# A change to a kernel

A Trainium2 kernel in raw Bass. Each change is traced through the code before it is run; then its result is given, and at the end why.

## The inputs

From the reference program:

~~~python
kernel_name = 'mk_gnn_resnorm_d1_gnn_r8_fbd0d4'
_drawn_inputs = setup_inputs
def setup_inputs(seed: int=0):
    np.random.seed(seed)
    _w = jnp.asarray
    def _rec_inputs():
        import jax
        import jax.numpy as jnp
        _gk = jax.random.key(seed)
        x = -0.0002117 + 1 * jax.random.normal(jax.random.fold_in(_gk, 1), (1250, 1024), jnp.float32)
        src = jax.random.randint(jax.random.fold_in(_gk, 2), (40000,), 0, 1250, jnp.int32)
        dst = jnp.minimum((1250 * jax.random.uniform(jax.random.fold_in(_gk, 3), (40000,)) ** 2.0).astype(jnp.int32), 9999)
        _o = jnp.argsort(dst, stable=True)
        src = src[_o]
        dst = dst[_o]
        return (x, src, dst)
    x, src, dst = _rec_inputs()
    def _L0_gnn_setup():
        import jax, jax.numpy as jnp
        import numpy as np
        N_NODES = 3125
        N_EDGES = 50000
        D = 1024
        def _sage_layer(h, edge_src, edge_dst, deg_inv, W_self, W_neigh, b):
            msg = h[edge_src]
            agg = jax.ops.segment_sum(msg, edge_dst, num_segments=h.shape[0])
            mean = agg * deg_inv[:, None]
            return h @ W_self + mean @ W_neigh + b
        key = jax.random.key(seed)
        ks = jax.random.split(key, 8)
        s = 1.0 / np.sqrt(D)
        return {'x': jax.random.normal(ks[0], (N_NODES, D), dtype=jnp.float32), 'edge_src': jax.random.randint(ks[1], (N_EDGES,), 0, N_NODES, dtype=jnp.int32), 'edge_dst': jax.random.randint(ks[2], (N_EDGES,), 0, N_NODES, dtype=jnp.int32), 'W_self0': jax.random.normal(ks[3], (D, D), dtype=jnp.float32) * s, 'W_neigh0': jax.random.normal(ks[4], (D, D), dtype=jnp.float32) * s, 'b0': jnp.zeros((D,), dtype=jnp.float32), 'W_self1': jax.random.normal(ks[5], (D, D), dtype=jnp.float32) * s, 'W_neigh1': jax.random.normal(ks[6], (D, D), dtype=jnp.float32) * s, 'b1': jnp.zeros((D,), dtype=jnp.float32)}
    _L0_gnn_all = _L0_gnn_setup()
    _L0_gnn_in = {k: v for k, v in _L0_gnn_all.items() if k in ('W_self0', 'W_neigh0', 'b0', 'W_self1', 'W_neigh1', 'b1')}
    del _L0_gnn_all
    return {'x': x, 'src': src, 'dst': dst, 'L0_gnn_W_self0': _L0_gnn_in['W_self0'], 'L0_gnn_W_neigh0': _L0_gnn_in['W_neigh0'], 'L0_gnn_b0': _L0_gnn_in['b0'], 'L0_gnn_W_self1': _L0_gnn_in['W_self1'], 'L0_gnn_W_neigh1': _L0_gnn_in['W_neigh1'], 'L0_gnn_b1': _L0_gnn_in['b1']}
def setup_inputs(seed=0):
    import zlib
    import numpy as np
    out = dict(_drawn_inputs(seed))
    spreads = {'L0_gnn_b0': (0.0, 0.1), 'L0_gnn_b1': (0.0, 0.1)}
    factors = {}
    for name, (base, spread) in spreads.items():
        noise = np.random.default_rng([zlib.crc32(name.encode()), seed]).standard_normal(out[name].shape)
        drawn = base * np.exp(spread * noise) if base else spread * noise
        out[name] = jnp.asarray(drawn.astype(out[name].dtype))
    for name, factor in factors.items():
        out[name] = (out[name] * factor).astype(out[name].dtype)
    return out
~~~

## The kernel

This version passes the check below. Parts that the changes do not touch are left out, as marked.

~~~python
from contextlib import ExitStack
import concourse.bass as bass
from concourse import mybir
ALU = mybir.AluOpType
ACT = mybir.ActivationFunctionType
AX = mybir.AxisListType
F32 = mybir.dt.float32
F16 = mybir.dt.float16
I32 = mybir.dt.int32
U16 = mybir.dt.uint16
RMAX = bass.bass_isa.ReduceOp.max
P = 128
WIN = 24
CK = 2
GR = 2
RING = 4
HOT = 8
LOT = 8
def gnn_kernel(nc, x, src, dst, Wn0, Ws0, b0, Wn1, Ws1, b1, out):
    N, D = x.shape
    E = src.shape[0]
    TP = 128
    EP = 125
    JT = -(-N // TP)
    NP = JT * TP
    LAST = N - (JT - 1) * TP
    KT = D // P
    HD = D // 2
    GE = CK * EP
    NG = E // GE
    NWIN = -(-N // WIN)
    NPAD = NP
    HN = JT * WIN
    assert TP == P and NWIN * WIN <= NPAD and D == P * KT and E == GE * NG and HD <= 512 and HN <= 512
    CH = [420, 420, N - 840]
    CO = [0, 420, 840]
    CD = [420, 420, NP - 840]
    DEG = (6, 7, 2)
    SELF = (4, 5, 3)
# ... lines 40 to 52 stand in the diff
            return ctx.enter_context(nc.sbuf_tensor(name, shape, dt))
        def sem(name):
            return ctx.enter_context(nc.semaphore(name))
        xz = sb("xz", [P, 2 * JT * D], F16)
        zh = sb("zh", [P, KT + 1, 2, BLK], F16)
        wn = sb("wn", [P, KT + 1, 2, D], F16)
        ws = sb("ws", [P, KT + 1, 2, D], F16)
# ... lines 60 to 71 left out
        b0c = sb("b0c", [P, KT], F32)
        b0h = sb("b0h", [P, KT], F32)
        mx = sb("mx", [P, 5 * KT + 16], F32)
        hmx = sb("hmx", [P, 3 * KT], F32)
        S = sb("S", [P, 64], F32)
        nwin_i = sb("nwin_i", [1, 2], I32)
        SG = sb("SG", [P, 2, GR], F32)
# ... lines 79 to 82 left out
        ps = ctx.enter_context(nc.psum_tensor("ps", [P, 8, 512], F32))
        xT = [xz[:, i * KT * NP:(i + 1) * KT * NP].rearrange("p (k n) -> p k n", k=KT) for i in range(2)]
# ... lines 85 to 92 left out
        qhot = scratch[:, 0:QH].rearrange("p (s c n) -> p s c n", s=HOT, c=CK)
        stage = scratch[:, QH:QH + RING * HN].bitcast(U16).rearrange("p (s j w) -> p s j w", s=RING, j=JT)
        stage32 = scratch[:, QH:QH + RING * HN].bitcast(I32).rearrange("p (s j w) -> p s j w", s=RING, j=JT)
        pre = scratch[:, 0:2 * 3 * 420].bitcast(F32).rearrange("p (n c) -> p n c", n=3)
        h32 = scratch[:, 2 * 3 * 420:4 * 3 * 420].bitcast(F32).rearrange("p (n c) -> p n c", n=3)
        dp = scratch[0:TP, 0:2 * NP].bitcast(F32).rearrange("p (j n) -> p j n", j=JT)
        eraw = xz[0:NR, 0:4 * RE].bitcast(I32).rearrange("p (t e) -> p t e", t=2)
        ef = xz[0:NR, 4 * RE:8 * RE].bitcast(F32).rearrange("p (t e) -> p t e", t=2)
        eb = xz[0:NR, 8 * RE:8 * RE + 4 * NG].bitcast(F32).rearrange("p (a g h) -> p a g h", a=2, h=GR)
# ... lines 102 to 108 stand in the diff
        obuf = [wnf[0:TP, 5 + i, :] for i in range(2)]
        def raw(w, k, n=1):
            return w[:, k + 1:k + 1 + n].rearrange("p k h d -> p k (h d)").bitcast(F32)
        rounded = scratch[0:TP, 0:NPAD]
# ... lines 113 to 115 left out
        def bank(b, n=2):
            return ps[:, b:b + n, :].rearrange("p b c -> p (b c)")
        col = {}
        def c(name, rows=P):
            i = col.setdefault(name, len(col))
            assert i < 64, name
            return S[0:rows, i:i + 1]
# ... lines 123 to 127 left out
        w_in = {n: sem(f"{n}_in") for n in ("ws0", "wn1", "ws1")}
# ... lines 129 to 137 left out
        edges_diag = sem("edges_diag")
        edges_spread = sem("edges_spread")
        table_ready = sem("table_ready")
        onehots_made = sem("onehots_made")
# ... lines 142 to 147 stand in the diff
        max_done = sem("max_done")
        maxes_ready = sem("maxes_ready")
        max_spread = sem("max_spread")
        scale_ready = sem("scale_ready")
        panel_ready = sem("panel_ready")
        high_ready = sem("high_ready")
        panel_out = sem("panel_out")
        w_high = sem("w_high")
        w_low = sem("w_low")
# ... lines 157 to 159 left out
        unit_ready = sem("unit_ready")
        pre_ready = sem("pre_ready")
# ... lines 162 to 179 left out
        o_stored = [sem(f"o_stored{i}") for i in range(2)]
        rest_made = sem("rest_made")
        rest_step = sem("rest_step")
        rest_stored = sem("rest_stored")
# ... lines 184 to 190 stand in the diff
        def load_weights(eng, name):
            _, buf, dram = WN[name]
            d = dram.rearrange("(k p) d -> p k d", p=P)
            for k in range(0, KT, 2):
                landed = wn0_in[k // 2] if name == "wn0" else w_in[name]
                eng.dma_start(raw(buf, k, 2), d[:, k:k + 2, :]).then_inc(landed, 16)
        def low_part(eng, name, k):
            n = SPLIT.index(name)
            eng.wait_ge(w_high, n * KT + k + 1)
            w, wr, _ = WN[name]
            eng.scalar_tensor_tensor(w[:, bass.ds(k, 1), 1, :].rearrange("p k d -> p (k d)"),
                                     wr[:, bass.ds(k + 1, 1)].rearrange("p k h d -> p (k h d)").bitcast(F32),
                                     c("s_" + name),
                                     w[:, bass.ds(k, 1), 0, :].rearrange("p k d -> p (k d)"),
                                     ALU.mult, ALU.subtract).then_inc(w_low, 1)
        UNITS, TILES = 3, 3 + 3 * KT
        def load_slices(eng, turn, start, width):
            for j in range(JT):
                if not (isinstance(turn, int) and turn == 0 and j < 2):
                    eng.wait_ge(rest_used, JT * turn + j - 1)
                eng.dma_start(slices[:, j % 2, 0:width], rest[:, j, bass.ds(start, width)]).then_inc(rest_in[j % 2], 16)
# ... lines 212 to 217 left out
        def _(sp):
            sp.dma_start(eraw[:, 0, :], dst.rearrange("(g e) -> g e", e=RE)).then_inc(edges_in, 16)
            sp.dma_start(eraw[:, 1, :], src.rearrange("(g e) -> g e", e=RE)).then_inc(edges_in, 16)
            for j in range(JT):
                rows = min(TP, N - j * TP)
                if rows < TP:
                    sp.wait_ge(x_tail_zero, 1)
                sp.dma_start(xraw[0:rows, j, :], x[j * TP:j * TP + rows, :]).then_inc(x_in[j], 16)
            load_weights(sp, "wn0")
# ... lines 227 to 233 stand in the diff
            with sp.If(nwin > 1):
                for j in range(JT):
                    sp.wait_ge(rest_made, j + 1)
                    sp.dma_start(rest[:, j, :], left).then_inc(rest_stored, 16)
                sp.wait_ge(rest_stored, 16 * JT)
                for n in range(3):
                    load_slices(sp, n, CO[n], CD[n])
# ... lines 241 to 247 stand in the diff
            def load_row(i, r, first=False):
                if not first:
                    sp.wait_ge(y_part, 2 * i + r - 1)
                rows = LAST if isinstance(i, int) and 2 * i + r == JT - 1 else TP
                sp.dma_start(xres[r][0:rows], x[bass.ds((2 * i + r) * TP, rows), :]).then_inc(x_again[r], 16)
            def store_row(i, r):
                for h in (1, 0):
                    half = slice(h * HD, (h + 1) * HD)
                    sp.wait_ge(o_ready[h], 2 * i + r + 1)
                    apart(sp)
                    rows = LAST if isinstance(i, int) and 2 * i + r == JT - 1 else TP
                    sp.dma_start(out[bass.ds((2 * i + r) * TP, rows), half], obuf[r][0:rows, half]).then_inc(o_stored[r], 16)
# ... lines 260 to 277 left out
            for r in range(2):
                sp.wait_ge(o_stored[r], 32 * IT)
        @block.gpsimd
        def _(pool):
            own = [0]
            def link(ins):
                own[0] += 1
                ins.then_inc(pool_step, 1)
                pool.wait_ge(pool_step, own[0])
# ... lines 287 to 297 left out
            nwin = pool.value_load(nwin_i[0:1, 0:1], min_val=1, max_val=NWIN)
            def add(s, r, first, base):
                if not first:
                    pool.wait_ge(counts_added, s)
                pool.wait_ge(counts_copied, s + 1)
                apart(pool)
                a = A32[0:TP, :, bass.ds(base, WIN // 2)]
                pool.tensor_tensor(a, a, stage32[0:TP, r], ALU.add).then_inc(counts_added, 1)
            def adds(i):
                _, bases = nc.values_load_multi_w_load_instructions(
                    base_i[0:1, bass.ds(LOT * i, LOT)], engines=[pool.engine], min_val=0,
                    max_val=(NPAD - WIN) // 2, skip_runtime_bounds_check_because="clamped where it is computed")
                for r in range(LOT):
                    add(LOT * i + r, r % RING, isinstance(i, int) and i == 0 and r == 0, bases[r])
            def low_ws0(k, step):
                v = ws[:, bass.ds(k + 1, 1)].rearrange("p k h d -> p (k h d)").bitcast(F32)
                if step == 0:
                    pool.wait_ge(w_high, KT + k + 1)
                    pool.tensor_tensor(v, v, c("s_ws0").to_broadcast([P, 1, D]), ALU.mult).then_inc(ws0_scaled, 1)
                else:
                    pool.wait_ge(ws0_scaled, k + 1)
                    pool.tensor_tensor(ws[:, bass.ds(k, 1), 1, :].rearrange("p k d -> p (k d)"), v,
                                       ws[:, bass.ds(k, 1), 0, :].rearrange("p k d -> p (k d)"),
                                       ALU.subtract).then_inc(w_low, 1)
            def spread(n):
                pool.wait_ge(maxes_ready, n + 1)
# ... lines 324 to 344 stand in the diff
                    with pool.Fori(0, NG // RING) as i:
                        for r in range(RING):
                            add(w * NG + RING * i + r, r, False, w * (WIN // 2))
            spread(4)
            pool.wait_ge(unit_ready, 3 * (KT - 1))
            pool.memset(zh[:, 0:KT, :, N:NP], 0.0).then_inc(h_tail_zero, 1)
# ... lines 351 to 353 left out
            def residual(i):
                for r in range(2):
                    pool.wait_ge(x_again[r], 16 * (i + 1))
                    pool.tensor_tensor(xres[r], xres[r], b1bc, ALU.add).then_inc(xb_ready, 1)
# ... lines 358 to 360 left out
        def _(pe):
            pe.wait_ge(consts_ready, 2)
            for t in range(2):
                pe.wait_ge(edges_float, t + 1)
                for b in range(GR * CK):
                    ins = pe.transpose(ps[0:EP, 6 + t, b * NR:(b + 1) * NR], ef[:, t, b * EP:(b + 1) * EP],
                                       ident[0:NR, 0:NR])
                ins.then_inc(edges_turned, 1)
# ... lines 369 to 371 left out
            def count(s, r, slot, banks):
                pe.wait_ge(onehots_made, s + 1)
                if not (isinstance(s, int) and s < banks):
                    pe.wait_ge(counts_copied, s - banks + 1)
                for k in range(CK):
                    ins = pe.matmul(ps[0:TP, 8 - banks + r, 0:HN], lohot[0:EP, slot, k, :],
                                    qhot[0:EP, slot, k, :],
                                    start=(k == 0), stop=(k == CK - 1))
                ins.then_inc(counts_ready, 1)
            for j in range(JT):
# ... lines 382 to 384 left out
                if j >= 3:
                    pe.wait_ge(panel_out, j - 2)
                for k in range(KT):
                    b, o = divmod(k * P, 512)
                    ins = pe.transpose(ps[:, 2 * (j % 3) + b, o:o + TP], xraw[0:TP, j, k * P:(k + 1) * P],
                                       ident[0:TP, 0:TP])
                ins.then_inc(panel_ready, 1)
                if j == 2:
                    for s in range(EARLY):
                        count(s, s % 2, s % HOT, 2)
            def panel(i, r, lhs, w, layer):
                t = 2 * i + r
# ... lines 397 to 407 stand in the diff
                        pe.wait_ge(h_low, 3 * (k + 1))
                    for a, bs in ((0, (0, 1)), (1, (0,))):
                        for b in bs:
                            for half in range(2):
                                ins = pe.matmul(ps[0:TP, 2 * r + half, :], lhs(a, k, t),
                                                w[:, k, b, half * HD:(half + 1) * HD],
                                                start=(k == 0 and a == 0 and b == 0),
                                                stop=(k == KT - 1 and a == 1))
                ins.then_inc(panel_ready, 1)
            def node_tiles(lhs, w, layer):
                for r in range(2):
                    panel(0, r, lhs, w, layer)
                with pe.Fori(1, IT - 1 + layer) as i:
                    for r in range(2):
                        panel(i, r, lhs, w, layer)
                if layer == 0:
                    for r in range(2):
                        panel(IT - 1, r, lhs, w, layer)
            pe.wait_ge(table_ready, 1)
# ... lines 427 to 448 stand in the diff
                        r = slice_in(pe, UNITS + 3 * f + n, j)
                        for a in range(2):
                            ins = pe.matmul(ps[:, n, 0:CH[n]], z[a], r[:, 0:CH[n]], start=(j == 0 and a == 0),
                                            stop=False)
                        ins.then_inc(rest_used, 1)
                    for a in range(2):
# ... lines 455 to 467 stand in the diff
                            pe.matmul(ps[:, DEG[n], 0:CD[n]], ones16[0:TP, :], r[:, 0:CD[n]], start=(j == 0),
                                      stop=False).then_inc(rest_used, 1)
                        ins = pe.matmul(ps[:, DEG[n], 0:CD[n]], ones16[0:TP, :], AF[0:TP, j, CO[n]:CO[n] + CD[n]],
                                        start=(j == 0 and not with_rest), stop=(j == JT - 1))
                    ins.then_inc(deg_ready, 1)
                neighbour_part(0, 0, with_rest)
                neighbour_part(0, 1, with_rest)
                pe.wait_ge(deg_read, 3)
# ... lines 476 to 482 stand in the diff
                neighbours(True)
            with pe.Else():
                neighbours(False)
# ... lines 486 to 492 stand in the diff
                g = 4 * (1 - r)
                if not first:
                    pe.wait_ge(y_part, t - 1)
                elif r == 1:
                    pe.wait_ge(panel_out, 3 * JT)
                for k in range(KT):
                    for a, bs in ((0, (0, 1)), (1, (0,))):
# ... lines 500 to 506 stand in the diff
                if first and r == 0:
                    pe.wait_ge(panel_out, 3 * JT)
                elif not first:
                    pe.wait_ge(y_ready, 2 * t - 2)
                if with_rest:
                    for j in range(JT):
                        w = slice_in(pe, TILES + t, j)
                        for b in range(2):
                            for half in range(2):
                                ins = pe.matmul(ps[0:TP, g + 2 + half, :], w[:, 0:TP],
                                                z1[b][:, j, half * HD:(half + 1) * HD],
                                                start=(j == 0 and b == 0), stop=False)
                        ins.then_inc(rest_used, 1)
                for half in range(2):
                    for j in range(JT):
                        for b in range(2):
                            ins = pe.matmul(ps[0:TP, g + 2 + half, :], AF[0:TP, j, bass.ds(t * TP, TP)],
# ... lines 524 to 526 left out
                    ins.then_inc(out_ready, 1)
# ... lines 528 to 538 left out
        def _(act):
            def take(s, r, banks):
                act.wait_ge(counts_ready, s + 1)
                if not (isinstance(s, int) and s < RING):
                    act.wait_ge(counts_added, s - RING + 1)
                act.activation(stage[0:TP, r], ps[0:TP, 8 - banks + r % banks, 0:HN].rearrange("p (j w) -> p j w", j=JT),
                               ACT.Copy).then_inc(counts_copied, 1)
# ... lines 546 to 554 left out
            for j in range(JT):
                act.wait_ge(panel_ready, j + 1)
                act.activation(xT[0][:, :, j * TP:(j + 1) * TP],
                               bank(2 * (j % 3)).rearrange("p (k n) -> p k n", n=P)[:, :, 0:TP],
                               ACT.Copy, scale=c("s_x")).then_inc(high_ready, 1)
                for s in {0: (4, 5), 1: (6,), 2: (7,)}.get(j, ()):
                    take(s, s % RING, 2)
                for k in {1: (0,), 2: (1,), 3: (2,), 4: (3,), 5: (4,), 6: (5, 6), 7: (7,)}.get(j, ()):
                    act.wait_ge(wn0_in[k // 2], 16)
                    act.activation(wn[:, KT, 0, :], raw(ws, k).rearrange("p k d -> p (k d)"), ACT.Abs,
                                   accum_out=mx[:, MC["wn0"] + k:MC["wn0"] + k + 1]).then_inc(sums_done, 1)
                    act.wait_ge(sums_done, JT + k + 1)
            def split(name, k):
                n = SPLIT.index(name)
                if name != "wn0":
                    act.wait_ge(w_low, n * KT + k)
                w, wr, _ = WN[name]
                act.activation(w[:, bass.ds(k, 1), 0, :].rearrange("p k d -> p (k d)"),
                               wr[:, bass.ds(k + 1, 1)].rearrange("p k h d -> p (k h d)").bitcast(F32),
                               ACT.Copy, scale=c("s_" + name)).then_inc(w_high, 1)
            def z0out(a, t):
                return zh[0:TP, 1:KT + 1, a, bass.ds(t * P, P)]
            def row_sums(k):
                act.wait_ge(w_in["ws0"], 16 * KT // 2)
                act.activation(wn[:, KT, 0, :], raw(ws, k).rearrange("p k d -> p (k d)"), ACT.Abs,
                               accum_out=mx[:, MC["ws0"] + k:MC["ws0"] + k + 1]).then_inc(sums_done, 1)
                act.wait_ge(sums_done, JT + KT + k + 1)
# ... lines 582 to 603 stand in the diff
                        act.activation(z0out(0, t), p.rearrange("p (f c) -> p f c", f=KT), ACT.Copy,
                                       scale=2.0 ** -13).then_inc(high_ready, 1)
                    else:
                        act.activation(z1[0][:, bass.ds(t, 1), :].rearrange("p j d -> p (j d)"), p, ACT.Copy,
                                       scale=c("s_z1", TP)).then_inc(high_ready, 1)
            act.wait_ge(scale_ready, 2)
            panels(0, 0)
            panels(1, 0, sums=True)
            act.wait_ge(scale_ready, 3)
# ... lines 613 to 618 stand in the diff
                with act.Fori(1, nwin) as w:
                    with act.Fori(0, NG // RING) as i:
                        for r in range(RING):
                            take(w * NG + RING * i + r, r, RING)
            def unit(f, n):
                v = 3 * f + n
                act.wait_ge(pre_ready, v + 1)
                apart(act)
                act.activation(h32[:, n, 0:CH[n]], pre[:, n, 0:CH[n]], ACT.Relu,
                               bias=b0h[:, bass.ds(f, 1)]).then_inc(h32_ready, 1)
                act.wait_ge(h32_ready, v + 1)
                act.activation(zflat[:, bass.ds(2 * f * BLK + CO[n], CH[n])], h32[:, n, 0:CH[n]],
                               ACT.Copy).then_inc(h_high, 1)
# ... lines 632 to 649 left out
            def finish(i, r, first):
# ... lines 651 to 656 left out
                act.activation(obuf[r][:, 0:HD], ybuf[r][:, 0:HD], ACT.Identity, bias=ln[0:TP, r, 3:4],
                               scale=ln[0:TP, r, 2:3]).then_inc(o_ready[0], 1)
# ... lines 659 to 664 left out
        def _(dve):
            own = [0]
            def link(ins):
                own[0] += 1
                ins.then_inc(dve_step, 1)
                dve.wait_ge(dve_step, own[0])
# ... lines 671 to 680 left out
            for m in range(2):
                for h in range(GR):
                    ins = dve.tensor_scalar(eb[:, m, :, h], ident[0:NR, 0:NR], SG[0:NR, m, h:h + 1], None, ALU.mult)
            ins.then_inc(edges_diag, 1)
# ... lines 685 to 713 left out
            dve.tensor_scalar(base_i[:], basebc[0:1], 0.5, None, ALU.mult).then_inc(table_ready, 1)
# ... lines 715 to 726 left out
            def onehots(s, r, row):
                if not (isinstance(s, int) and s < HOT):
                    dve.wait_ge(counts_ready, s - HOT + 1)
                for k in range(CK):
                    b = (r % GR) * CK + k
                    dve.tensor_scalar(lohot[0:EP, r, k, :], iota_lo[0:EP, :], lo[0:EP, b, bass.ds(row, 1)],
                                      None, ALU.is_equal)
                    ins = dve.tensor_scalar(qhot[0:EP, r, k, :], iota_q[0:EP, :], q[0:EP, b, bass.ds(row, 1)],
                                            None, ALU.is_equal)
                ins.then_inc(onehots_made, 1)
            def pow2(name, source):
                link(dve.tensor_scalar(c("t_" + name), source, 2.0 ** -40, None, ALU.max))
                link(dve.tensor_scalar(c("p_" + name).bitcast(I32), c("t_" + name).bitcast(I32), 0x7F800000, None,
                                       ALU.bitwise_and))
                link(dve.reciprocal(c("r_" + name), c("p_" + name)))
            def scale(name):
                n = ORDER.index(name)
                dve.wait_ge(max_spread, n + 1)
                pow2(name, c("all" + name))
                link(dve.tensor_scalar(c("s_" + name), c("r_" + name), 8192.0, None, ALU.mult))
            def signal(s):
                dve.sem_inc(s, 1)
# ... lines 749 to 755 left out
            def xlow(j):
                dve.wait_ge(high_ready, j + 1)
                dve.scalar_tensor_tensor(xT[1][:, :, j * TP:(j + 1) * TP],
                                         bank(2 * (j % 3)).rearrange("p (k n) -> p k n", n=P)[:, :, 0:TP],
                                         c("s_x"), xT[0][:, :, j * TP:(j + 1) * TP],
                                         ALU.mult, ALU.subtract).then_inc(panel_out, 1)
# ... lines 762 to 780 left out
                    tensor_max("wn0", KT, MC["wn0"])
# ... lines 782 to 785 left out
            def low(t, r, layer):
                dve.wait_ge(high_ready, (1 + layer) * JT + t + 1)
                p = bank(2 * r)[0:TP]
                if layer == 0:
                    dve.scalar_tensor_tensor(zh[0:TP, 1:KT + 1, 1, bass.ds(t * P, P)],
                                             p.rearrange("p (f c) -> p f c", f=KT), 2.0 ** -13,
                                             zh[0:TP, 1:KT + 1, 0, bass.ds(t * P, P)],
                                             ALU.mult, ALU.subtract).then_inc(panel_out, 1)
                else:
                    dve.scalar_tensor_tensor(z1[1][:, bass.ds(t, 1), :].rearrange("p j d -> p (j d)"), p,
                                             c("s_z1", TP), z1[0][:, bass.ds(t, 1), :].rearrange("p j d -> p (j d)"),
                                             ALU.mult, ALU.subtract).then_inc(panel_out, 1)
            def nothing(i, m):
# ... lines 799 to 831 stand in the diff
                        low(2 * i + r - 1, 1 - r, 1)
                    for m in range(2):
                        extra(i, 2 * r + m)
            nwin = dve.value_load(nwin_i[0:1, 0:1], min_val=1, max_val=NWIN)
            with dve.If(nwin > 1):
                with dve.Fori(1, nwin) as w:
                    dve.wait_ge(onehots_made, w * NG)
                    n_step = [0]
                    def step(ins):
                        n_step[0] += 1
                        ins.then_inc(win_step, 1)
                        dve.wait_ge(win_step, (w - 1) * 7 + n_step[0])
                    step(dve.tensor_scalar(basebc[:], basebc[:], float(WIN), None, ALU.add))
                    find_q(step)
                    apart(dve)
# ... lines 847 to 867 stand in the diff
                for j in range(JT):
                    if j:
                        dve.wait_ge(rest_stored, 16 * j)
                    dve.tensor_copy(rounded, A[0:TP, j, :]).then_inc(rest_step, 1)
# ... lines 872 to 875 left out
            for n in range(3):
                dve.wait_ge(deg_ready, n + 1)
                dve.tensor_scalar(dinvbc[:, CO[n]:CO[n] + CD[n]], ps[:, DEG[n], 0:CD[n]], 1.0, c("r_ca"),
                                  ALU.max, ALU.mult).then_inc(deg_read, 1)
            dve.wait_ge(deg_read, 3)
            def hlow(f, n):
                dve.wait_ge(h_high, 3 * f + n + 1)
                dve.tensor_tensor(zflat[:, bass.ds((2 * f + 1) * BLK + CO[n], CH[n])], h32[:, n, 0:CH[n]],
                                  zflat[:, bass.ds(2 * f * BLK + CO[n], CH[n])], ALU.subtract).then_inc(h_low, 1)
                dve.tensor_reduce(hmx[:, bass.ds(3 * f + n, 1)], h32[:, n, 0:CH[n]], AX.X,
                                  ALU.max).then_inc(hmax_done, 1)
            def unit(f, n):
                v = 3 * f + n
                dve.wait_ge(unit_ready, v + 1)
# ... lines 890 to 897 stand in the diff
                        d = dinvbc[:, CO[n]:CO[n] + CD[n]]
                        link(dve.reciprocal(d, d))
                    unit(f, n)
                    if n:
                        hlow(f, n - 1)
                    elif not (isinstance(f, int) and f == 0):
# ... lines 904 to 910 left out
            tensor_max("wn1", KT // 2, MC["wn1"])
# ... lines 912 to 921 left out
            dve.wait_ge(max_spread, ORDER.index("h") + 1)
# ... lines 923 to 934 left out
            groups(1, lambda i, m: wmax("ws1", 2 * m))
            dve.wait_ge(max_done, 2 * (KT // 2))
            tensor_max("ws1", KT // 2, MC["ws1"])
# ... lines 938 to 941 left out
                groups(i, lambda i, m: low_part(dve, "ws1", 4 * i - 8 + m))
            groups(4, nothing)
            low(JT - 1, 1, 1)
            def finish(i, r, first):
# ... lines 946 to 953 left out
                dve.scalar_tensor_tensor(y, bank(g)[0:TP], c("cs1", TP), xres[r], ALU.mult, ALU.add).then_inc(y_part, 1)
                dve.wait_ge(y_part, t + 1)
                for h in range(2):
# ... lines 957 to 959 left out
                    dve.scalar_tensor_tensor(yh, ps[0:TP, g + 2 + h, :], dinvT[0:TP, bass.ds(t, 1)], yh,
                                             ALU.mult, ALU.add).then_inc(y_ready, 1)
                    dve.wait_ge(y_ready, 2 * t + h + 1)
                    apart(dve)
                    ins = dve.bn_stats(st[0:TP, r, 6 * h:6 * h + 6], yh)
                ins.then_inc(stat_ready, 1)
# ... lines 966 to 969 left out
                dve.tensor_scalar(ln[0:TP, r, 0:1], mv[0:TP, r, 1:2], 1e-5, None, ALU.add).then_inc(var_ready, 1)
                dve.wait_ge(std_ready, t + 1)
                dve.reciprocal(ln[0:TP, r, 2:3], ln[0:TP, r, 1:2]).then_inc(rstd_ready, 1)
                dve.wait_ge(rstd_ready, t + 1)
                dve.scalar_tensor_tensor(ln[0:TP, r, 3:4], mv[0:TP, r, 0:1], -1.0, ln[0:TP, r, 2:3],
                                         ALU.mult, ALU.mult).then_inc(shift_ready, 1)
# ... lines 976 to 979 left out
                dve.tensor_scalar(obuf[r][:, HD:D], y[:, HD:D], ln[0:TP, r, 2:3], ln[0:TP, r, 3:4],
                                  ALU.mult, ALU.add).then_inc(o_ready[1], 1)
# ... lines 982 to 1003 left out
~~~

## The check

Each version is built for the chip and then run in the instruction-level simulator with its race detector on. The run must end, and the outputs must be finite and agree with the reference within bounds. A version can fail by a data race, a semaphore race, a deadlock, NaN or inf, wrong values, a read of memory that it has not written, or a refusal by the build. The simulator fills memory that was never written with NaN and refuses most reads of bytes that still belong to an earlier tile.

## Change 1, to the kernel above

~~~diff
--- before.py
+++ after.py
@@ -40,13 +40,18 @@
     BLK = JT * P
     RE = GR * GE
     NR = NG // GR
-    GT = NG // JT
+    GT = 8
     EARLY = HOT
-    LATE = NG - EARLY - (JT - 1) * GT
-    GK = GT // KT
     IT = JT // 2
+    KEPT = KT - 1
+    WIDE = (JT - 2, JT - 1)
+    FIRST = EARLY + GT * (JT + len(WIDE))
     SAME = 7
-    assert GT == GK * KT and GT % HOT == 0 and GT == 2 * LOT and LATE % HOT == 0 and 0 < LATE <= GT and NR * RE == E
+    assert GT == KT == HOT == LOT and FIRST + GT * KEPT == NG and NR * RE == E
+    def groups_of(t):
+        if not isinstance(t, int) or t < WIDE[0]:
+            return EARLY + GT * t, GT
+        return EARLY + GT * t + GT * (t - WIDE[0]), 2 * GT
     assert SAME * GE + 2 * (GE - 1) <= 2048 + GE
     with ExitStack() as ctx:
         def sb(name, shape, dt):
@@ -102,7 +107,8 @@
         lt = xz[:, 8 * RE + 4 * NG:8 * RE + 10 * NG].bitcast(F32).rearrange("p (a g) -> p a g", a=3)
         gflag = lt[:, 2]
         unread = xz[:, 16 * D:17 * D]
-        wnf = wn[:].rearrange("p k h d -> p k (h d)").bitcast(F32)
+        selfb = wn[:].rearrange("p k h d -> p (k h d)").bitcast(F32)[:, 0:KEPT * N]
+        wnf = ws[:].rearrange("p k h d -> p k (h d)").bitcast(F32)
         b1bc = wnf[0:TP, 0, :]
         xres = [wnf[0:TP, 1 + i, :] for i in range(2)]
         ybuf = [wnf[0:TP, 3 + i, :] for i in range(2)]
@@ -142,6 +148,9 @@
         counts_ready = sem("counts_ready")
         counts_copied = sem("counts_copied")
         counts_added = sem("counts_added")
+        self_summed = sem("self_summed")
+        self_kept = sem("self_kept")
+        cs_ready = sem("cs_ready")
         passed = sem("passed")
         sums_done = sem("sums_done")
         win_step = sem("win_step")
@@ -184,7 +193,7 @@
         rest_in = [sem(f"rest_in{i}") for i in range(2)]
         rest_used = sem("rest_used")
         block = ctx.enter_context(nc.Block())
-        WN = {"wn0": (wn, ws, Wn0), "ws0": (ws, ws, Ws0), "wn1": (wn, wn, Wn1), "ws1": (ws, ws, Ws1)}
+        WN = {"wn0": (wn, ws, Wn0), "ws0": (ws, ws, Ws0), "wn1": (ws, ws, Wn1), "ws1": (wn, wn, Ws1)}
         ORDER = ["x", "b0", "wn0", "ws0", "wn1", "h", "ws1"]
         SPLIT = ["wn0", "ws0", "wn1", "ws1"]
         MC = {"x": 0} | {n: JT + KT * m for m, n in enumerate(SPLIT)}
@@ -227,7 +236,7 @@
             sp.dma_start(b0c[:], b0.rearrange("(f p) -> p f", p=P), allow_slow_non_contiguous=True).then_inc(b0_in, 16)
             sp.wait_ge(w_low, KT)
             load_weights(sp, "ws0")
-            sp.wait_ge(panel_ready, 2 * JT)
+            sp.wait_ge(self_summed, 3 * KT)
             load_weights(sp, "wn1")
             sp.wait_ge(table_ready, 1)
             nwin = sp.value_load(nwin_i[0:1, 0:1], min_val=1, max_val=NWIN)
@@ -241,7 +250,7 @@
                 with sp.Fori(0, KT) as f:
                     for n in range(3):
                         load_slices(sp, UNITS + 3 * f + n, CO[n], CH[n])
-            sp.wait_ge(unit_ready, 3 * KT)
+            sp.wait_ge(pre_ready, 3 * KT)
             load_weights(sp, "ws1")
             sp.wait_ge(panel_ready, 3 * JT)
             sp.dma_start(b1bc, b1.rearrange("(a d) -> a d", a=1).to_broadcast([TP, D])).then_inc(b1_in, 16)
@@ -324,21 +333,19 @@
                 pool.partition_all_reduce(c("all" + ORDER[n]), c("max" + ORDER[n]), P, RMAX).then_inc(max_spread, 1)
             spread(0)
             pool.wait_ge(A_zeroed, 1)
-            for i in range(EARLY // LOT):
-                adds(i)
+            adds(0)
             spread(1)
             spread(2)
-            with pool.Fori(EARLY // LOT, (EARLY + 3 * GT + GT // 2) // LOT) as i:
+            with pool.Fori(1, 4) as i:
                 adds(i)
             spread(3)
-            for i in range((EARLY + 3 * GT + GT // 2) // LOT, (EARLY + 4 * GT) // LOT):
-                adds(i)
+            adds(4)
             pool.wait_ge(scale_ready, 3)
             with pool.Fori(4, JT - 3) as t:
+                adds(t + 1)
                 for m in range(2):
-                    adds(EARLY // LOT + t * (GT // LOT) + m)
                     low_ws0(t - 4, m)
-            with pool.Fori(EARLY // LOT + (JT - 3) * (GT // LOT), NG // LOT) as i:
+            with pool.Fori(JT - 2, NG // LOT) as i:
                 adds(i)
             with pool.If(nwin > 1):
                 with pool.Fori(1, nwin) as w:
@@ -397,11 +404,11 @@
                 pe.wait_ge(panel_out, (1 + layer) * JT + t - 1)
                 if layer == 1 and isinstance(t, int) and t == 1:
                     pe.wait_ge(pre_ready, 3 * KT)
+                s0, n = groups_of(t)
                 for k in range(KT):
                     if layer == 0:
-                        for g in range(k * GK, (k + 1) * GK):
-                            if not (isinstance(t, int) and t == JT - 1 and g >= LATE):
-                                count(EARLY + t * GT + g, g % RING, g % HOT, RING)
+                        for g in range(k * n // KT, (k + 1) * n // KT):
+                            count(s0 + g, g % RING, g % HOT, RING)
                         if isinstance(i, int) and t == 0:
                             pe.wait_ge(w_low, k + 1)
                     elif isinstance(i, int) and t == 0:
@@ -427,22 +434,37 @@
             nwin = pe.value_load(nwin_i[0:1, 0:1], min_val=1, max_val=NWIN)
             pe.wait_ge(panel_out, JT)
             node_tiles(lambda a, k, t: xT[a][:, k, bass.ds(t * TP, TP)], wn, 0)
+            def self_part(f, n, b, counts=None):
+                for k in range(KT):
+                    if counts is not None and (KT * n + k) % 3 == 0:
+                        g = (KT * n + k) // 3
+                        count(counts + g, g % RING, g % HOT, RING)
+                    if isinstance(f, int) and f == 1 and n == 0:
+                        pe.wait_ge(w_low, KT + k + 1)
+                    for a, h in ((0, 0), (0, 1), (1, 0)):
+                        ins = pe.matmul(ps[:, b, 0:CH[n]], ws[:, k, a, bass.ds(f * P, P)],
+                                        xT[h][:, k, CO[n]:CO[n] + CH[n]],
+                                        start=(k == 0 and a == 0 and h == 0), stop=(k == KT - 1 and a == 1))
+                ins.then_inc(self_summed, 1)
+            for n in range(3):
+                if n == 2:
+                    pe.wait_ge(panel_out, 2 * JT)
+                self_part(1, n, n, FIRST)
+            with pe.Fori(2, KT) as f:
+                for n in range(3):
+                    pe.wait_ge(self_kept, 3 * f + n - 5)
+                    self_part(f, n, n, FIRST - GT + f * GT)
             with pe.If(nwin > 1):
                 with pe.Fori(1, nwin) as w:
                     with pe.Fori(0, NG // HOT) as i:
                         for r in range(HOT):
                             count(w * NG + HOT * i + r, r % RING, r, RING)
-            def self_part(f, n):
+            pe.wait_ge(counts_copied, nwin * NG)
+            for n in range(3):
+                self_part(0, n, SELF[n])
+            def neighbour_part(f, n, with_rest):
                 if not isinstance(f, int):
                     pe.wait_ge(pre_ready, 3 * f + n - 2)
-                for k in range(KT):
-                    if isinstance(f, int) and n == 0:
-                        pe.wait_ge(w_low, KT + k + 1)
-                    for a, b in ((0, 0), (0, 1), (1, 0)):
-                        pe.matmul(ps[:, SELF[n], 0:CH[n]], ws[:, k, a, bass.ds(f * P, P)],
-                                  xT[b][:, k, CO[n]:CO[n] + CH[n]],
-                                  start=(k == 0 and a == 0 and b == 0), stop=(k == KT - 1 and a == 1))
-            def neighbour_part(f, n, with_rest):
                 for j in range(JT):
                     z = [zflat[0:TP, bass.ds((2 * f + 2 + a) * BLK + j * P, P)] for a in range(2)]
                     if with_rest:
@@ -455,13 +477,10 @@
                         ins = pe.matmul(ps[:, n, 0:CH[n]], z[a], AF[0:TP, j, CO[n]:CO[n] + CH[n]],
                                         start=(j == 0 and a == 0 and not with_rest), stop=(j == JT - 1 and a == 1))
                 ins.then_inc(unit_ready, 1)
-            pe.wait_ge(counts_copied, nwin * NG)
-            for n in range(3):
-                if n == 2:
-                    pe.wait_ge(panel_out, 2 * JT)
-                self_part(0, n)
             def neighbours(with_rest):
                 for n in range(3):
+                    if DEG[n] < 3:
+                        pe.wait_ge(self_kept, 3 * KEPT)
                     for j in range(JT):
                         if with_rest:
                             r = slice_in(pe, n, j)
@@ -476,7 +495,6 @@
                 neighbour_part(0, 2, with_rest)
                 with pe.Fori(1, KT) as f:
                     for n in range(3):
-                        self_part(f, n)
                         neighbour_part(f, n, with_rest)
             pe.wait_ge(A_ready, 1)
             with pe.If(nwin > 1):
@@ -486,7 +504,7 @@
             pe.wait_ge(w_low, 3 * KT)
             pe.wait_ge(pre_ready, 3 * KT - 1)
             pe.wait_ge(h_tail_zero, 1)
-            node_tiles(lambda a, k, t: zh[:, k, a, bass.ds(t * TP, TP)], wn, 1)
+            node_tiles(lambda a, k, t: zh[:, k, a, bass.ds(t * TP, TP)], ws, 1)
             pe.wait_ge(w_low, 4 * KT)
             def tile(i, r, first, with_rest):
                 t = 2 * i + r
@@ -500,7 +518,7 @@
                         for b in bs:
                             for half in range(2):
                                 ins = pe.matmul(ps[0:TP, g + half, :], zh[:, k, a, bass.ds(t * TP, TP)],
-                                                ws[:, k, b, half * HD:(half + 1) * HD],
+                                                wn[:, k, b, half * HD:(half + 1) * HD],
                                                 start=(k == 0 and a == 0 and b == 0),
                                                 stop=(k == KT - 1 and a == 1))
                 ins.then_inc(self_ready, 1)
@@ -582,22 +600,23 @@
             def panels(i, layer, splits=None, sums=False):
                 for r in range(2):
                     t = 2 * i + r
-                    for g in range(GT):
-                        if layer == 0 and isinstance(t, int) and t == 0 and g % GK == 0:
-                            for k in range(0 if g == 0 else g // GK + 1, min(g // GK + 2, KT)):
+                    s0, n = groups_of(t)
+                    for g in range(n if layer == 0 else GT):
+                        if layer == 0 and isinstance(t, int) and t == 0:
+                            for k in range(0 if g == 0 else g + 1, min(g + 2, KT)):
                                 split("wn0", k)
-                        if layer == 0 and not (isinstance(t, int) and t == JT - 1 and g >= LATE):
-                            take(EARLY + t * GT + g, g % RING, RING)
+                        if layer == 0:
+                            take(s0 + g, g % RING, RING)
                         if splits == "ws0":
                             if isinstance(t, int) and t == JT - 1:
-                                if g in (7, 8, 9):
-                                    split(splits, KT - 10 + g)
+                                if g in (3, 4, 5):
+                                    split(splits, KT - 6 + g)
                             elif g == 6:
                                 split(splits, t - 4)
-                        elif splits and g in (3, 9):
-                            split(splits, 4 * i - 8 + 2 * r + g // 6)
-                        if sums and g % 2 and g < (6 if r else 10):
-                            row_sums(5 * r + g // 2)
+                        elif splits and g in (1, 5):
+                            split(splits, 4 * i - 8 + 2 * r + g // 4)
+                        if sums and g < (3 if r else 5):
+                            row_sums(5 * r + g)
                     act.wait_ge(panel_ready, (1 + layer) * JT + t + 1)
                     p = bank(2 * r)[0:TP]
                     if layer == 0:
@@ -613,6 +632,14 @@
             with act.Fori(2, 4) as i:
                 panels(i, 0, "ws0")
             panels(4, 0, "ws0")
+            act.wait_ge(cs_ready, 1)
+            with act.Fori(0, KEPT) as m:
+                for n, some in enumerate(((0, 1, 2), (3, 4, 5), (6, 7))):
+                    for g in some:
+                        take(FIRST + m * GT + g, g % RING, RING)
+                    act.wait_ge(self_summed, 3 * m + n + 1)
+                    act.activation(selfb[:, bass.ds(m * N + CO[n], CH[n])], ps[:, n, 0:CH[n]], ACT.Copy,
+                                   scale=c("cs")).then_inc(self_kept, 1)
             act.wait_ge(table_ready, 1)
             nwin = act.value_load(nwin_i[0:1, 0:1], min_val=1, max_val=NWIN)
             with act.If(nwin > 1):
@@ -799,33 +826,52 @@
                 pass
             def z_tile(i, r, extra=None):
                 t = 2 * i + r
-                first = isinstance(t, int) and t == 0
-                for g in range(GT):
-                    if first and g % GK == 0:
-                        low_part(dve, "wn0", g // GK)
-                    if not (first and g % 2 or isinstance(t, int) and t == JT - 1 and g >= LATE):
-                        n = HOT + g // 2 if first else g
-                        onehots(EARLY + t * GT + n, n % HOT, EARLY // GR + t * (GT // GR) + n // GR)
-                    if g == 6 and not first:
-                        low(t - 1, 1 - r, 0)
+                s0, n = groups_of(t)
+                for g in range(n):
+                    if isinstance(t, int) and t == 0:
+                        low_part(dve, "wn0", g)
+                    else:
+                        onehots(s0 + g, g % HOT, (s0 // GR if isinstance(s0, int) else EARLY // GR + t * (GT // GR)) + g // GR)
+                        if g == 6:
+                            low(t - 1, 1 - r, 0)
                     if extra:
                         extra(g)
             def max_ws0(g):
-                if g == GT - 5:
+                if g == 3:
                     dve.wait_ge(sums_done, JT + KT + KT)
                     tensor_max("ws0", KT, MC["ws0"])
-                if g == GT - 1:
+                if g == 7:
                     scale("ws0")
                     signal(scale_ready)
+            def mul(o, a, b, f=1.0):
+                link(dve.scalar_tensor_tensor(c(o), c(a), f, c(b), ALU.mult, ALU.mult))
             for t in range(4):
                 z_tile(t // 2, t % 2, max_ws0 if t == 3 else None)
             with dve.Fori(2, JT // 2 - 1) as i:
                 for r in range(2):
                     z_tile(i, r)
+            link(dve.tensor_tensor(c("pw"), c("p_wn0"), c("p_ws0"), ALU.add))
+            mul("bound", "p_x", "pw", 4.0)
+            dve.wait_ge(max_spread, ORDER.index("b0") + 1)
+            link(dve.tensor_tensor(c("bound"), c("bound"), c("allb0"), ALU.add))
+            pow2("h", c("bound"))
+            link(dve.tensor_scalar(c("s_h"), c("r_h"), 2.0 ** 14, None, ALU.mult))
+            mul("cs", "p_x", "p_ws0", 2.0 ** -26)
+            mul("cs", "cs", "s_h")
+            signal(cs_ready)
+            mul("ca", "p_x", "p_wn0", 2.0 ** -13)
+            mul("ca", "ca", "s_h")
+            link(dve.reciprocal(c("r_ca"), c("ca")))
+            link(dve.tensor_scalar(b0h[:], b0c[:], c("s_h"), None, ALU.mult))
             z_tile(JT // 2 - 1, 0, lambda g: low_part(dve, "ws0", {3: 3, 11: 4}[g]) if g in (3, 11) else None)
-            z_tile(JT // 2 - 1, 1)
-            for k in range(5, KT):
-                low_part(dve, "ws0", k)
+            z_tile(JT // 2 - 1, 1, lambda g: low_part(dve, "ws0", g - 5) if g in (10, 11, 12) else None)
+            for g in range(GT):
+                onehots(FIRST + g, g, (FIRST + g) // GR)
+                if g == 3:
+                    low(JT - 1, 1, 0)
+            with dve.Fori(1, KEPT) as m:
+                for g in range(GT):
+                    onehots(FIRST + m * GT + g, g, FIRST // GR + m * (GT // GR) + g // GR)
             def groups(i, extra):
                 for r in range(2):
                     if not (isinstance(i, int) and i == 0 and r == 0):
@@ -847,21 +893,6 @@
                     with dve.Fori(0, NG // HOT) as i:
                         for r in range(HOT):
                             onehots(w * NG + HOT * i + r, r, i * (HOT // GR) + r // GR)
-            def mul(o, a, b, f=1.0):
-                link(dve.scalar_tensor_tensor(c(o), c(a), f, c(b), ALU.mult, ALU.mult))
-            link(dve.tensor_tensor(c("pw"), c("p_wn0"), c("p_ws0"), ALU.add))
-            mul("bound", "p_x", "pw", 4.0)
-            dve.wait_ge(max_spread, ORDER.index("b0") + 1)
-            link(dve.tensor_tensor(c("bound"), c("bound"), c("allb0"), ALU.add))
-            pow2("h", c("bound"))
-            link(dve.tensor_scalar(c("s_h"), c("r_h"), 2.0 ** 14, None, ALU.mult))
-            mul("cs", "p_x", "p_ws0", 2.0 ** -26)
-            mul("cs", "cs", "s_h")
-            mul("ca", "p_x", "p_wn0", 2.0 ** -13)
-            mul("ca", "ca", "s_h")
-            link(dve.reciprocal(c("r_ca"), c("ca")))
-            link(dve.tensor_scalar(b0h[:], b0c[:], c("s_h"), None, ALU.mult))
-            low(JT - 1, 1, 0)
             dve.wait_ge(counts_added, nwin * NG)
             apart(dve)
             with dve.If(nwin > 1):
@@ -890,8 +921,12 @@
                 dve.tensor_tensor(pre[:, n, 0:CH[n]], ps[:, n, 0:CH[n]], dinvbc[:, CO[n]:CO[n] + CH[n]],
                                   ALU.mult).then_inc(dsum, 1)
                 dve.wait_ge(dsum, v + 1)
-                dve.scalar_tensor_tensor(pre[:, n, 0:CH[n]], ps[:, SELF[n], 0:CH[n]], c("cs"), pre[:, n, 0:CH[n]],
-                                         ALU.mult, ALU.add).then_inc(pre_ready, 1)
+                if isinstance(f, int) and f == 0:
+                    dve.scalar_tensor_tensor(pre[:, n, 0:CH[n]], ps[:, SELF[n], 0:CH[n]], c("cs"), pre[:, n, 0:CH[n]],
+                                             ALU.mult, ALU.add).then_inc(pre_ready, 1)
+                else:
+                    dve.tensor_tensor(pre[:, n, 0:CH[n]], pre[:, n, 0:CH[n]],
+                                      selfb[:, bass.ds((f - 1) * N + CO[n], CH[n])], ALU.add).then_inc(pre_ready, 1)
             def units(f):
                 for n in range(3):
                     if isinstance(f, int) and f == 0:
~~~

### Trace

**Step 1: inventory.**
- Constants: GT 16→8, KEPT=7, WIDE=(8,9), FIRST, `groups_of`.
- `selfb` is a float32 view of `wn`; `wnf` moves to `ws`.
- New semaphores are `self_summed`, `self_kept` and `cs_ready`.
- `WN`: wn1 goes to `ws`, ws1 to `wn`.
- SP: wn1 waits `self_summed`, ws1 waits `pre_ready`.
- Pool: regrouped `adds`.
- PE: `panel` counts by `groups_of`; self parts f=1..7 run early in banks 0..2, f=0 in banks 4, 5, 3; `neighbour_part` inherits the `pre_ready` wait; layer 1 operands swap.
- ACT: new take and split placement, and a KEPT loop writing `selfb`.
- DVE: new one-hot schedule, earlier scale arithmetic, `unit` adds `selfb`.

**Step 2: constants.** N=1250, JT=10, KT=8, NG=160. FIRST = 8+8·12 = 104, and 104+56 = 160, so the assert holds. `groups_of` gives t=0: 8..15, t=7: 64..71, t=8: 72..87, t=9: 88..103. In layer 0, register t covers only 2..7, all narrow; tiles 8 and 9 are Python integers on all three engines. Every s0 is a multiple of 8, so `g % RING` and `g % HOT` still match s.

**Step 3: one-hots.** Tile 0 now makes none, while PE counts 8..15. Are those made? The old tile 0 began at n=HOT+0, i.e. s=16, so 8..15 come from unchanged lines before it. Tile 1 starts at s=16, row 8. The tail makes 104..111, and m=1..6 makes 112..159, last row 79. All 160 appear once.

**Step 4: Pool adds.** Indices are 0; 1..3; 4; 5,6,7; 8..19, which is 160 adds. Does `spread(3)` deadlock? It follows s=31. DVE at tile 3, g=3 waits `sums_done` 26. ACT row sum 7 follows take s=34, which needs `counts_added` 31; 32 are done. Row sums are 5 in tile 2 and 3 in tile 3, reaching 10+8+8=26. `scale("ws0")` at g=7 then follows the spread.

**Step 5: splits.** Tile 0: ACT splits 0,1 at g=0, then g+1, up to 7 at g=6; DVE takes low parts 0..7. For ws0, ACT splits 0..3 in tiles 4..7, 4 in tile 8, and 5,6,7 in tile 9 at g=3,4,5. Pool lows are 0,1,2; DVE lows are 3,4 in tile 8 and 5,6,7 in tile 9 at g=10,11,12. The tight place is ACT split 6 after take s=92, needing `w_low` 14. DVE reaches low 5 after one-hot s=98, which needs `counts_ready` 91. PE can count to s=96 with 93 copied. Split 7 similarly needs low 6 after one-hot 99, i.e. `counts_ready` 92. No cycle.

**Step 6: bank 0 and 1 reuse.** `self_part(1, 0, 0, FIRST)` writes bank 0 while the explicit `panel_out, 2 * JT` wait precedes only n=2. Could DVE still read tile 8 there? `low(8)` issues at g=6 of DVE tile 9. PE's first action is `count(104)`, which waits `onehots_made` 105, incremented by later DVE instructions. The Trainium skill's page on PSUM calls the VectorE queue strict FIFO. The same completion order already carries the unsignalled instructions inside `onehots`, which signals only its last. `low(8)` itself waited for ACT's `high_ready` 19. Closed. Bank 2 waits `panel_out` 20; `low(9)` follows one-hot 107, which needs `counts_ready` 100, available without the n=2 part.

**Step 7: early self loop.** Multiples of 3 of KT·n+k give counts g=0,1,2 / 3,4,5 / 6,7, equal to ACT's tuples. PE bases are 104 at f=1, 112 at f=2, 152 at f=7. `self_kept` waits are 1 at f=2,n=0 and 18 at f=7,n=2, exactly the previous use of that bank. ACT waits `self_summed` 3m+n+1: 1 first, 21 last. ACT takes precede each keep, and PE issues those counts before finishing that part, so neither side waits on a future item.

**Step 8: f=0 and neighbours.** After `counts_copied, nwin * NG`, banks 4 and 5 are free; bank 3 was freed by `panel_out` 20. DEG uses 6, 7, 2; before bank 2, PE waits `self_kept` 21, covering banks 0..2 for the later parts. `neighbour_part(0, 2)` follows `deg_read` 3. For f≥1 the removed self part carried the `pre_ready` wait, and `neighbour_part` now has 3f+n-2: the earlier reader of bank n.

**Step 9: `selfb` bytes.** 7·1250 = 8750 float32 values against 9·2·1024/2 = 9216. The flattened view is indexed by m·N+CO; the last end is 8750. Who last reads `wn`? PE layer 0, closed by ACT's `panel_ready` 20. ACT's Abs scratch in block 8 is its own and was waited through `sums_done`. DVE reads `selfb` only after `unit_ready`, whose producer had waited `self_kept` 21. ws1 overwrites it after `pre_ready` 24.

**Step 10: `ws` reuse.** wn1 loads after `self_summed` 24 = 21+3, when every ws0 matmul has ended. PE reaches f=0 without needing wn1. b1 follows `panel_ready` 30, after layer 1 has read `ws`. Final tiles read `wn` after `w_low` 32. The in-place split handles both, since block k is written only after low k-1. Several wn1 handling lines are left out.

**Step 11: scalars.** `cs` needs p_x, p_wn0, p_ws0 and s_h; ws0's scale ended in tile 3. Each result is linked before `signal(cs_ready)`, and ACT waits for it. ACT Copy with a per-partition scale from PSUM to SBUF is already used with s_x. DVE sums m=f-1, the matching slice, so values keep the same scale. ACT layer 1 splits at g=1,5 give 4i-8+2r+{0,1}, covering 0..7.

**Step 12: windows.** DVE's window code still waits `onehots_made` w·NG, and PE and ACT both enter it after the kept loop, in the same group order.

**Step 13: weighing.** No fault is met. The riskiest access is PE's write of bank 0 at f=1, closed by `pe.wait_ge(onehots_made, s + 1)` inside `count`, which lies behind `low(8)` on DVE's queue. The remaining risk lies in left-out wn1 lines. The forecast is a pass.

Verdict before the run: it passes the check (chance of passing: 83 in 100).

### Result

The version passed the check. It also gave the right result on a Trainium2 chip.

## Why change 1 passed

A near version failed with a data race:

~~~text
PsumBankConflict: PSUM bank conflict (core 0): PE WRITE(ps) and the earlier Activation READ(ps) both use PSUM bank 2, partitions 0-31, and nothing orders them: the earlier instruction is Activation instruction #243 and engine PE is only synchronized with Activation instructions through #242.
Prior Instruction I-6208 : ACT Activation out=[dt.float32@wn_set:R[Activation_tmp_6206][[9216, 128], [1, 410]]] in=[dt.float32@ps_set+1024:[[4096, 128], [1, 410]], 0, dt.float32@S_set+17:[[64, 128], [1, 1]], 0] func=ActivationFunctionType.Copy  update:S[self_kept]++1
[cut]
~~~

From that version to this one:

~~~diff
--- before.py
+++ after.py
@@ -464,7 +464,5 @@
                 self_part(0, n, SELF[n])
             def neighbour_part(f, n, with_rest):
-                if isinstance(f, int):
-                    pe.wait_ge(self_kept, 3 * KEPT - 2 + n)
-                else:
+                if not isinstance(f, int):
                     pe.wait_ge(pre_ready, 3 * f + n - 2)
                 for j in range(JT):
@@ -482,4 +480,6 @@
             def neighbours(with_rest):
                 for n in range(3):
+                    if DEG[n] < 3:
+                        pe.wait_ge(self_kept, 3 * KEPT)
                     for j in range(JT):
                         if with_rest:
~~~

The easiest place to break is bank 2 as PE moves from the early self parts to the degree sums. ACT's kept copy for f=7, n=2 reads `ps[:, n, 0:CH[n]]`, that is bank 2 with 1250 - 840 = 410 columns. With one window it follows the last `take`, so `pe.wait_ge(counts_copied, nwin * NG)` covers that take but not the copy. `DEG = (6, 7, 2)` then puts the third degree sum in bank 2.

This version waits first: `if DEG[n] < 3: pe.wait_ge(self_kept, 3 * KEPT)`, value 21, all 7 · 3 copies. `neighbour_part(0, n)` comes later in PE's order, so banks 0 to 2 are covered too.

The near version waited for 19 + n, but only inside `neighbour_part`, after the degree matmuls. Its message shows a 410-wide ACT copy from `ps_set+1024` (bank 2) that updates `self_kept`, with PE synchronized only through the instruction before it. That fits the last take and the last copy. The PE write is not named, but the printed code leaves only the bank 2 degree matmul: `self_part(0, ...)` uses banks 4, 5 and 3, the early self parts from f=2 on wait on `self_kept` for the previous copy of their bank, those of f=1 come before every kept copy, and `neighbour_part(0, 2)` waited for 21.

The deciding rule is in the message and on the Trainium skill's PSUM page: two engines must not touch one bank and quadrant at the same time, so the accesses need an order. The chip result was right for this version; the near version on the chip is not run.

The trace in hindsight. The forecast was right. Step 8 decided it: it places the `self_kept` wait for 21 ahead of the bank 2 degree sum and notes that it covers banks 0 to 2. Step 13 named another access as riskiest, PE's bank 0 write at f=1, closed by the one-hot wait behind `low(8)`; the run reported no conflict there.

The recounts hold: 160 adds, `counts_ready` 91 and 92, `self_kept` 1 to 18, `self_summed` 24, 8750 of 9216 values.

Step 3 rested on left-out lines for one-hots 8 to 15, and step 10 on left-out wn1 lines; the pass settles both for the simulated run.

To carry over. When a change puts a new engine's read on a PSUM bank, list every later writer of that bank by number, including ones reached through a table such as `DEG`, and check that the wait for the last read stands before the first of them, since a semaphore raised by an earlier instruction on the reading engine does not cover it.
